# A change to a kernel

A Trainium2 kernel in raw Bass. Each change is traced through the code before it is run; then its result is given, and at the end why.

## The inputs

From the reference program:

~~~python
kernel_name = 'mk_xattn_seq_d4_seqx_r8_8b941d'
~~~

The reference program's inputs, by name, type and shape:

~~~text
x: float32 [8, 256, 256]
ctx_1024: float32 [8, 1601, 128]
pos_1xS: int32 [1, 256]
mask_BxS_ik0: int32 [8, 256]
mask_BxS2_bk0: bool [8, 1601]
L0_xattn_ln_in_w: float32 [256]
L0_xattn_ln_post_attn_w: float32 [256]
L0_xattn_ln_post_cross_w: float32 [256]
L0_xattn_v_qkv: float32 [256, 768]
L0_xattn_l_qkv: float32 [256, 768]
L0_xattn_v_dense: float32 [256, 256]
L0_xattn_l_dense: float32 [256, 256]
L0_xattn_cq_w: float32 [256, 128]
L0_xattn_ckv_w: float32 [128, 256]
L0_xattn_cdense_w: float32 [128, 256]
L0_xattn_v_gate: float32 [256, 688]
L0_xattn_v_up: float32 [256, 688]
L0_xattn_v_down: float32 [688, 256]
L0_xattn_l_gate: float32 [256, 688]
L0_xattn_l_up: float32 [256, 688]
L0_xattn_l_down: float32 [688, 256]
L1_xattn_ln_q_g: float32 [256]
L1_xattn_ln_q_b: float32 [256]
L1_xattn_Wq: float32 [256, 1024]
L1_xattn_Wkv: float32 [128, 2048]
L1_xattn_Wo: float32 [1024, 256]
L1_xattn_attn_gate: float32 [1]
L1_xattn_ln_ff_g: float32 [256]
L1_xattn_ln_ff_b: float32 [256]
L1_xattn_W1: float32 [256, 1024]
L1_xattn_W2: float32 [1024, 256]
L1_xattn_ff_gate: float32 [1]
L2_xattn_W_mem: float32 [256, 128]
L2_xattn_W_gate: float32 [256, 512]
L2_xattn_b_gate: float32 [256]
L2_xattn_norm_w: float32 [256]
L3_xattn_W_mem: float32 [256, 128]
L3_xattn_W_gate: float32 [256, 512]
L3_xattn_b_gate: float32 [256]
L3_xattn_norm_w: float32 [256]
~~~

## The kernel

This version passes the check below. Parts that the changes do not touch are left out, as marked.

~~~python
import numpy as np
import concourse.bass as bass
from concourse import mybir
from contextlib import ExitStack
F32, F32R, BF16 = mybir.dt.float32, mybir.dt.float32r, mybir.dt.bfloat16
I32, U8 = mybir.dt.int32, mybir.dt.uint8
ACT, ALU, AX = mybir.ActivationFunctionType, mybir.AluOpType, mybir.AxisListType
P = 128
B, S, D = 8, 256, 256
DC = D // P
C = 128
NK = 1601
KT = -(-NK // P)
KLAST = NK - (KT - 1) * P
NKP = NK + NK % 2
MW = -(-NKP // 4)
NC = 4
KCH = [(i * (NKP // 8 * 2), NKP // 8 * 2 if i < NC - 1 else NKP - i * (NKP // 8 * 2)) for i in range(NC)]
# ... lines 19 to 25 left out
class Phase:
# ... lines 27 to 40 left out
    def sb(self, name, shape, dt=F32):
        return self.stack.enter_context(self.nc.sbuf_tensor(f"{self.name}_{name}", shape, dt))
    def banks(self, name, n, width=512):
        return [self.stack.enter_context(self.nc.psum_tensor(f"{self.name}_{name}{k}", [P, width], F32))
                for k in range(n)]
# ... lines 46 to 280 left out
    def batch(b, p, last=False):
# ... lines 282 to 298 left out
def self_attention(nc, c, q_d, k_d, v_d, out_d):
    with Phase(nc, "self") as ph:
# ... lines 301 to 308 left out
        av, rsum, out = ph.sb("av", [P, S]), ph.sb("rsum", [P, S]), ph.sb("out", [P, 2, S])
        max_ps, s0_ps, s1_ps, av_ps, sum_ps = (ph.banks(n, m) for n, m in (("max", 2), ("s0", 2), ("s1", 1), ("av", 1), ("sum", 1)))
        loaded, stored = ph.sems2("loaded"), ph.sems2("stored")
        kr_ready, qd_ready, qdr_ready, max_ready, maxed, diag_ready = (
# ... lines 313 to 316 left out
        with nc.Block() as block:
# ... lines 318 to 403 left out
            def _(pe):
                prime(pe, max_ready, s0_ready, s1_ready, av_ready, sum_ready)
                def maxima(u, heads):
                    b, p, g, n = u
                    if 0 in heads:
                        pe.wait_ge(kr_ready, b + 1 + PRIME)
                        pe.wait_ge(qdr_ready, n + 1 + PRIME)
                    for j in heads:
                        pe.wait_ge(maxed, n * 4 + j - 1 + PRIME)
                        for t in range(2):
                            o = max_ps[j % 2][:, t * S:(t + 1) * S]
                            nc.tensor.matmul(o, qd_r[:, j, t * P:(t + 1) * P], k_r[:, p, g // 2], start=True, stop=False)
                            last = nc.tensor.matmul(o, c["ident_b"][:], c["causal"][:, t], start=False, stop=True)
                        last.then_inc(max_ready, 1)
                def scores(u, t):
                    b, p, g, n = u
                    lo = t * P
                    for h in range(2):
                        if t == 0:
                            o = s0_ps[h][:].rearrange("p (h s) -> p h s", h=2)
                        else:
                            o = s1_ps[0][:, h * 2 * P:(h + 1) * 2 * P].rearrange("p (h s) -> p h s", h=2)
                        two = slice(2 * h, 2 * h + 2)
                        nc.tensor.matmul(o, k[:, p, g // 2, t * P:(t + 1) * P], qd[:, g % 2, two, lo:S], start=True, stop=False)
                        nc.tensor.matmul(o[:, :, 0:P], c["ident_b"][:],
                                         c["causal_tb"][:, t, lo:lo + P].unsqueeze(1).to_broadcast([P, 2, P]),
                                         start=False, stop=False)
                        last = nc.tensor.matmul(o, c["ones_r"][:], diag[:, g % 2, two, lo:S], start=False, stop=True)
                    last.then_inc(s1_ready if t else s0_ready, 1)
# ... lines 433 to 777 left out
def cross_attention_0(nc, src, c, q_d, out_d):
    with Phase(nc, "cross0") as ph:
# ... lines 780 to 785 left out
        partmax, negmax = ph.sb("partmax", [P, 2, 2, 2, NC]), ph.sb("negmax", [P, 2, 4])
        diag = ph.sb("diag", [P, 4, S], F32R)
        probs = ph.sb("probs", [P, 4, 4, S])
        av, ln_sum = ph.sb("av", [P, S]), ph.sb("ln_sum", [P, S])
        rsum, out = ph.sb("rsum", [P, S]), ph.sb("out", [P, 2, S])
        m_ps, s_ps, av_ps = ph.banks("m", 2, 1024), ph.banks("s", 3), ph.banks("av", 1)[0]
# ... lines 792 to 795 left out
        max_ready, maxed, negmax_ready, diag_ready, shift_ready, shifted = (
            ph.sem(n) for n in ("max_ready", "maxed", "negmax_ready", "diag_ready", "shift_ready", "shifted"))
        s_ready, probs_ready, probs_used, av_copied, sum_ready, rsum_ready, out_ready = (
            ph.sem(n) for n in ("s_ready", "probs_ready", "probs_used", "av_copied", "sum_ready", "rsum_ready", "out_ready"))
        NM = 4 * NC
        ROWS = (slice(0, 64), slice(64, P))
        K_PAIR = ((0, NKP // 8 * 2), (NKP // 8 * 4, (NKP - NKP // 8 * 4) // 2))
# ... lines 803 to 817 left out
        with nc.Block() as block:
# ... lines 819 to 877 left out
            def _(act):
# ... lines 879 to 888 left out
                def values(u, i):
                    b, p, g, n = u
                    act.wait_ge(vp_ready, b * 2 + i + 1 + PRIME)
                    if i == 0:
                        counted(act, probs_used, (b - 1) * NG * KT)
                    full = KT - 1 - 8 if i else 8
                    last = nc.scalar.activation(
                        v[:, p, 8 * i:8 * i + full, :, 0:CHD],
                        m_ps[V_SET[i]][:, 0:full * C].rearrange("p (t h d) -> p t h d", t=full, h=NH), ACT.Copy)
                    if i:
                        last = nc.scalar.activation(
                            v[0:KLAST, p, KT - 1, :, 0:CHD],
                            m_ps[V_SET[i]][0:KLAST, full * C:(full + 1) * C].rearrange("p (h d) -> p h d", h=NH), ACT.Copy)
                    last.then_inc(cv_ready, 1)
                def exponentials(of_tile, r):
# ... lines 904 to 909 left out
                    nc.scalar.activation(probs[0:w, buf, 2 * r:2 * r + 2],
                                         s_ps[bank(of_tile, r)][0:w].rearrange("p (h s) -> p h s", h=2),
                                         ACT.Exp, scale=CHD ** -0.5).then_inc(probs_ready, 1)
                def copy_av(u):
                    b, p, g, n = u
                    act.wait_ge(probs_used, (n + 1) * KT + PRIME)
                    act.wait_ge(out_ready, n + PRIME)
                    nc.scalar.activation(av[:], av_ps[:, 0:S], ACT.Copy).then_inc(av_copied, 1)
# ... lines 918 to 969 left out
            def _(dve):
                prime(dve, k_ready, maxed, negmax_ready, shifted)
                def k_half(u, i, h):
                    b, p, g, n = u
                    k0, w = K_PAIR[i]
                    dve.wait_ge(k_high_ready, n * 4 + 2 * i + h + 1 + PRIME)
                    nc.vector.scalar_tensor_tensor(ks[:, g, k0 + h * w:k0 + (h + 1) * w], m_ps[K_SET[i]][:, h * 512:h * 512 + w],
                                                   c["low"][:, 1:2], k_high[:, i, h, 0:w], ALU.mult, ALU.add).then_inc(k_ready, 1)
                def maxima(u, q):
                    b, p, g, n = u
                    (jt, i), w = divmod(q, NC), KCH[q % NC][1]
                    if q == 0:
                        dve.wait_ge(negmax_ready, n * 2 - 1 + PRIME)
                    dve.wait_ge(max_ready, n * NM + q + 1 + PRIME)
                    if q == 8:
                        dve.wait_ge(negmax_ready, n * 2 + PRIME)
                    nc.vector.tensor_reduce(partmax[:, :, jt // 2, jt % 2, i:i + 1], m_pair(M_SET[q], w), AX.X, ALU.max
                                            ).then_inc(maxed, 1)
                def negative_maxima(u, j):
                    b, p, g, n = u
                    dve.wait_ge(maxed, n * NM + 8 * j + 8 + PRIME)
# ... lines 991 to 993 left out
                def add_shift(u):
                    b, p, g, n = u
                    dve.wait_ge(shift_ready, n + 1 + PRIME)
                    nc.vector.tensor_tensor(qd[:, g].rearrange("p j s -> p (j s)"), m_ps[SHIFT_SET][:, 0:2 * S],
                                            qd[:, g].rearrange("p j s -> p (j s)"), ALU.add).then_inc(shifted, 1)
# ... lines 999 to 1035 left out
            def _(pe):
                prime(pe, kp_ready, vp_ready, max_ready, shift_ready, s_ready, probs_used, sum_ready)
                pe.wait_ge(w_ready, 32)
                def k_chunk(u, i, h):
                    b, p, g, n = u
                    k0, w = K_PAIR[i]
# ... lines 1042 to 1054 left out
                def maxima(u, q):
                    b, p, g, n = u
                    (jt, i), (k0, w) = divmod(q, NC), KCH[q % NC]
                    j, t = divmod(jt, 2)
                    if q == 0:
                        pe.wait_ge(k_ready, (n + 1) * 4 + PRIME)
                        pe.wait_ge(q_loaded[g % 2], (b * 2 + g // 2 + 1) * 64)
                    for r in range(2):
                        last = nc.tensor.matmul(m_ps[M_SET[q]][:, r * 512:r * 512 + w], qd[ROWS[r], g, j, t * P:(t + 1) * P],
                                                ks[ROWS[r], g, k0:k0 + w], start=True, stop=True)
                    last.then_inc(max_ready, 1)
# ... lines 1066 to 1072 left out
                def scores(of_tile):
                    (b, p, g, n), t = of_tile
                    w = width(t)
                    if t == 0:
                        pe.wait_ge(shifted, n + 1 + PRIME)
                    for r in range(2):
                        k = g * KT * 2 + 2 * t + r
                        pe.wait_ge(probs_ready, b * NG * KT * 2 + (k - 2 if k > 2 else (-1, 0, 0)[k]) + PRIME)
                        nc.tensor.matmul(s_ps[bank(of_tile, r)][0:w], ks[ROWS[r], g, t * P:t * P + w], qd[ROWS[r], g],
                                         start=True, stop=True).then_inc(s_ready, 1)
                def values(of_tile):
                    (b, p, g, n), t = of_tile
                    w = width(t)
                    pe.wait_ge(probs_ready, (n * KT + t + 1) * 2 + PRIME)
                    if t == 0:
                        pe.wait_ge(cv_ready, (b + 1) * 2 + PRIME)
                        pe.wait_ge(av_copied, n + PRIME)
                    for j in range(4):
                        last = nc.tensor.matmul(av_ps[32 * j:32 * j + 32, 0:S], v[0:w, p, t, 4 * g + j],
                                                probs[0:w, (g * KT + t) % 4, j], start=(t == 0), stop=(t == KT - 1))
                    last.then_inc(probs_used, 1)
                def max_item(nxt, after, q):
# ... lines 1095 to 1097 left out
                    if q == 4:
                        pe.wait_ge(maxed, done + 4 + PRIME)
# ... lines 1100 to 1109 left out
                    else:
                        pe.wait_ge(maxed, done + SAME_SET[q] + PRIME)
                    maxima(nxt, q)
                def max_after_item(nxt, after, q):
                    if q == 3:
                        pe.wait_ge(shifted, nxt[3] + 1 + PRIME)
                    else:
                        pe.wait_ge(maxed, (after[3] * NM + 2 if q == 2 else nxt[3] * NM + 15 + q) + PRIME)
                    maxima(after, q)
                def ahead(u):
# ... lines 1120 to 1129 left out
                    for q in range(NM):
                        if q < 2:
                            pe.wait_ge(cv_ready, q + 1 + PRIME)
                        else:
                            pe.wait_ge(maxed, SAME_SET[q] + PRIME)
                        maxima(u, q)
                    pe.wait_ge(maxed, NM + PRIME)
                    shift(u)
                    for q in range(4):
                        if q == 3:
                            pe.wait_ge(maxed, NM + 1 + PRIME)
                        else:
                            pe.wait_ge(shifted, 1 + PRIME)
                            pe.wait_ge(maxed, NM + q + PRIME)
# ... lines 1144 to 1147 left out
                def step(u, nxt):
                    b, p, g, n = u
                    after = nxt and following(nxt, NG)
                    for t in range(1, KT + 1):
# ... lines 1152 to 1156 left out
                        if nxt and t == shift_at:
                            pe.wait_ge(maxed, (after[3] * NM + 1 if after else (n + 1) * NM + 15) + PRIME)
# ... lines 1159 to 1161 left out
                        if after and t in k_at:
                            pe.wait_ge(maxed, (n + 1) * NM + (5 if k_at[t] == 0 else 11) + PRIME)
# ... lines 1164 to 1170 left out
                        if nxt and nxt[2] == 0 and t == v_at:
                            for i in range(2):
                                pe.wait_ge(maxed, (n + 1) * NM + 8 + i + PRIME)
# ... lines 1174 to 1178 left out
                    if after:
                        pe.wait_ge(maxed, after[3] * NM + 3 + PRIME)
                    elif nxt:
                        pe.wait_ge(maxed, (n + 2) * NM + PRIME)
                    else:
                        pe.wait_ge(ln_ready, n + PRIME)
                    nc.tensor.matmul(m_ps[SUM_SET][:, 0:S], c["sum8"][:], av[:], start=True, stop=True).then_inc(sum_ready, 1)
# ... lines 1186 to 1189 left out
def cross_attention_1(nc, src, c, masked_d, q_d, out_d):
    with Phase(nc, "cross1") as ph:
# ... lines 1192 to 1197 left out
        partmax, negmax = ph.sb("partmax", [P, 4, NC]), ph.sb("negmax", [P, 4])
        diag = ph.sb("diag", [P, 2, S], F32R)
        bias = ph.sb("bias", [P, 2, KT])
        NPB = 8
        probs, acc = ph.sb("probs", [P, NPB, 2, S]), ph.sb("acc", [P, 2, 2, S])
        ln_sum = ph.sb("ln_sum", [P, S])
        av, rsum, out = ph.sb("av", [P, S]), ph.sb("rsum", [P, S]), ph.sb("out", [P, 2, S])
        s_ps, r_ps, av_ps = ph.banks("s", 2, 1024), ph.banks("r", 3), ph.banks("av", 1)[0]
# ... lines 1206 to 1209 left out
        max_ready, maxed, negmax_ready, diag_ready, shift_ready, shifted = (
            ph.sem(n) for n in ("max_ready", "maxed", "negmax_ready", "diag_ready", "shift_ready", "shifted"))
        s_ready, probs_ready, probs_used, added, av_copied, sum_ready, rsum_ready, out_ready = (
            ph.sem(n) for n in ("s_ready", "probs_ready", "probs_used", "added", "av_copied", "sum_ready", "rsum_ready", "out_ready"))
        NM = 4 * NC
        EARLY = 2 * PRIME
        ROWS = (slice(0, 64), slice(64, P))
        SETS = [range(t, min(t + 2, KT)) for t in range(0, KT, 2)]
        NS = len(SETS)
# ... lines 1219 to 1235 left out
        with nc.Block() as block:
# ... lines 1237 to 1266 left out
            def _(pool):
# ... lines 1268 to 1272 left out
                def add(u, t):
                    b, p, g, n = u
                    w = width(t)
                    pool.wait_ge(probs_ready, n * KT + t + 1 + PRIME)
                    if t == 1:
                        pool.wait_ge(sum_ready, n - 1 + PRIME)
                    else:
                        pool.wait_ge(added, n * (KT - 1) + t - 1 + EARLY)
                    slot = g * KT + t
                    left = probs[:, (slot - 1) % NPB] if t == 1 else acc[0:w, g % 2]
                    nc.gpsimd.tensor_tensor(acc[0:w, g % 2], left, probs[0:w, slot % NPB], ALU.add).then_inc(added, 1)
                def result(u):
# ... lines 1285 to 1288 left out
                    nc.gpsimd.tensor_tensor(out[:, g % 2], av[:], rsum[:], ALU.mult).then_inc(out_ready, 1)
# ... lines 1290 to 1305 left out
            def _(act):
                act.preload_act_table_set(EXP_LN)
                prime(act, kh_ready, v_ready, probs_ready, av_copied, ln_ready, rsum_ready)
                def k_high(u, i):
                    b, p, g, n = u
                    k0, w = KCH[i]
                    act.wait_ge(kp_ready, n * NC + i + 1 + PRIME)
                    counted(act, s_ready, (n - 2) * NS + SETS_READ[i])
                    nc.scalar.activation(k_hi[:, g % 2, k0:k0 + w], r_ps[K_BANK[i]][:, 0:w], ACT.Copy).then_inc(kh_ready, 1)
# ... lines 1315 to 1322 left out
                def exponential(u, t):
                    b, p, g, n = u
                    w, number, s = width(t), n * KT + t, t // 2
                    if t == 0 and g == 0:
                        act.wait_ge(bias_ready, b + 1)
                    act.wait_ge(s_ready, n * NS + s + 1 + PRIME)
                    act.wait_ge(probs_used, number - NPB + 1 + EARLY)
                    act.wait_ge(added, n * (KT - 1) + (t - NPB + 1 if t < NPB else max(t - NPB, 1)) + EARLY)
                    src_ = s_ps[(g * NS + s) % 2][0:w].rearrange("p (h x) -> p h x", h=2)[:, :, t % 2 * S:t % 2 * S + S]
                    nc.scalar.activation(probs[0:w, (g * KT + t) % NPB], src_, ACT.Exp,
                                         scale=XHD ** -0.5, bias=bias[0:w, p, t:t + 1]).then_inc(probs_ready, 1)
                def copy_av(u):
                    b, p, g, n = u
                    act.wait_ge(probs_used, (n + 1) * KT + EARLY)
                    act.wait_ge(out_ready, n + PRIME)
                    nc.scalar.activation(av[:], av_ps[:, 0:S], ACT.Copy).then_inc(av_copied, 1)
# ... lines 1339 to 1355 left out
                def slot(u, nxt, s):
# ... lines 1357 to 1364 left out
                    elif nxt:
                        for t in SETS[0]:
                            exponential(nxt, t)
                    if after and s in k_at:
                        k_high(after, k_at[s])
                    if s < NS - 1:
                        for hb, t, j in made:
                            v_tile(hb, t, V_BANK[j])
                    if s == NS - 1:
                        copy_av(u)
                def step(u, nxt):
                    for s in range(1, NS):
# ... lines 1377 to 1385 left out
            def _(dve):
                prime(dve, k_ready, qh_ready, maxed, negmax_ready, diag_ready, shifted)
                def queries(u):
                    b, p, g, n = u
                    if g == 0:
                        counted(dve, probs_ready, (b - 1) * NP * KT)
                        nc.vector.tensor_scalar(bias[:, p], c["key_bias"][:, b, :], 1.0, None, ALU.mult).then_inc(bias_ready, 1)
                    dve.wait_ge(q_loaded[g % 2], (b * (NP // 2) + g // 2 + 1) * 16)
                    counted(dve, s_ready, (n - 1) * NS)
                    dve.wait_ge(q_ready, n - 1 + PRIME)
                    nc.vector.tensor_copy(q_hi[:, g % 2], qp[:, g % 2]).then_inc(qh_ready, 1)
                def k_low(u, i):
                    b, p, g, n = u
                    k0, w = KCH[i]
                    dve.wait_ge(kh_ready, n * NC + i + 1 + PRIME)
                    nc.vector.tensor_tensor(k_lo[:, g % 2, k0:k0 + w], r_ps[K_BANK[i]][:, 0:w],
                                            k_hi[:, g % 2, k0:k0 + w], ALU.subtract).then_inc(k_ready, 1)
                def maxima(u, q):
                    b, p, g, n = u
                    i, th = divmod(q, 4)
                    m = th % 2 * 2 + th // 2
                    if q == 0:
                        dve.wait_ge(negmax_ready, n + PRIME)
                    dve.wait_ge(max_ready, n * NM + q + 1 + PRIME)
                    nc.vector.tensor_reduce(partmax[:, m, i:i + 1], r_ps[MAX_BANK[q]][:, 0:KCH[i][1]], AX.X, ALU.max
                                            ).then_inc(maxed, 1)
                def diagonals(u):
                    b, p, g, n = u
                    dve.wait_ge(maxed, (n + 1) * NM + PRIME)
                    dve.wait_ge(diag_ready, n + PRIME)
                    nc.vector.tensor_reduce(negmax[:], partmax[:], AX.X, ALU.max, negate=True).then_inc(negmax_ready, 1)
# ... lines 1417 to 1425 left out
                def ahead(u):
                    second = following(u, NP)
                    queries(u)
                    for i in range(NC):
                        k_low(u, i)
                    for q in range(NM):
                        maxima(u, q)
# ... lines 1433 to 1435 left out
                    for i in range(NC):
                        k_low(second, i)
                def step(u, nxt):
# ... lines 1439 to 1442 left out
                    for q in range(0, 12):
                        maxima(nxt, q)
                    if after:
                        k_low(after, 0)
                    for q in range(12, 16):
                        maxima(nxt, q)
# ... lines 1449 to 1458 left out
            def _(pe):
                prime(pe, kp_ready, vp_ready, max_ready, shift_ready, s_ready, probs_used, probs_used, sum_ready)
                pe.wait_ge(w_ready, 32)
                def k_chunk(u, i):
                    b, p, g, n = u
                    k0, w = KCH[i]
                    if i == 0:
                        pe.wait_ge(loaded[p], half(b, p) * 32 + 32)
                    nc.tensor.matmul(r_ps[K_BANK[i]][:, 0:w], wk[:, g], cm[:, p, k0:k0 + w], start=True, stop=True
# ... lines 1468 to 1474 left out
                def maxima(u, q):
                    b, p, g, n = u
                    (i, th), (k0, w) = divmod(q, 4), KCH[q // 4]
                    t, h = divmod(th, 2)
                    if q % 4 == 0:
                        pe.wait_ge(kh_ready, n * NC + i + 1 + PRIME)
                    if q == 0:
                        pe.wait_ge(qh_ready, n + 1 + PRIME)
                    nc.tensor.matmul(r_ps[MAX_BANK[q]][:, 0:w], q_hi[ROWS[h], g % 2, t * P:(t + 1) * P],
                                     k_hi[ROWS[h], g % 2, k0:k0 + w], start=True, stop=True).then_inc(max_ready, 1)
# ... lines 1485 to 1491 left out
                def scores(u, s):
                    b, p, g, n = u
                    x = g % 2
                    pe.wait_ge(probs_ready, n * KT + (2 * s - 2 if s else -1) + PRIME)
                    if s == 0:
                        pe.wait_ge(shifted, n + 1 + PRIME)
                        pe.wait_ge(q_ready, n + 1 + PRIME)
                        pe.wait_ge(k_ready, (n + 1) * NC + PRIME)
                    for t in SETS[s]:
                        w, keys = width(t), slice(t * P, t * P + width(t))
                        o = [s_ps[(g * NS + s) % 2][0:w, h * 512 + t % 2 * S:h * 512 + t % 2 * S + S] for h in range(2)]
                        for h in range(2):
                            nc.tensor.matmul(o[h], k_hi[ROWS[h], x, keys], q_hi[ROWS[h], x], start=True, stop=False)
                        for h in range(2):
                            nc.tensor.matmul(o[h], k_hi[ROWS[h], x, keys], q_lo[ROWS[h], x], start=False, stop=False)
                        for h in range(2):
                            nc.tensor.matmul(o[h], k_lo[ROWS[h], x, keys], q_hi[ROWS[h], x], start=False, stop=False)
                        for h in range(2):
                            last = nc.tensor.matmul(o[h], c["ones_r"][ROWS[h], 0:w], shf[ROWS[h], x], start=False, stop=True)
                    last.then_inc(s_ready, 1)
                def values(u, s):
                    b, p, g, n = u
                    for t in SETS[s]:
                        w = width(t)
                        pe.wait_ge(probs_ready, n * KT + t + 1 + PRIME)
                        if t == 0:
                            pe.wait_ge(v_ready, (b * 2 + g // 4 + 1) * KT + PRIME)
                            pe.wait_ge(av_copied, n + PRIME)
                        for h in range(2):
                            d0 = g % 4 * P + h * XHD
                            last = nc.tensor.matmul(av_ps[h * XHD:(h + 1) * XHD, 0:S], v[0:w, g // 4, t, d0:d0 + XHD],
                                                    probs[0:w, (g * KT + t) % NPB, h], start=(t == 0), stop=(t == KT - 1))
                        last.then_inc(probs_used, 1)
                def sums(u):
                    b, p, g, n = u
                    pe.wait_ge(added, (n + 1) * (KT - 1) + EARLY)
                    for h in range(2):
                        last = nc.tensor.matmul(r_ps[SUM_BANK][h * XHD:(h + 1) * XHD, 0:S], c["ones"][:, 0:XHD], acc[:, g % 2, h],
                                                start=True, stop=True)
                    last.then_inc(sum_ready, 1)
                def ahead(u):
                    second = following(u, NP)
                    for i in range(NC):
# ... lines 1535 to 1544 left out
                    for q in range(NM):
                        if q > 2:
                            pe.wait_ge(maxed, MAX_FREED[q] + PRIME)
                        maxima(u, q)
                    pe.wait_ge(maxed, NM + PRIME)
                    shift(u)
                    for i in range(NC):
                        if i == 1:
                            pe.wait_ge(shifted, 1 + PRIME)
                        if i == 3:
                            pe.wait_ge(k_ready, NC + 1 + PRIME)
                        k_chunk(second, i)
                    scores(u, 0)
                MAX_FREED = {3: 1, 4: 3, 5: 4, 6: 2, 7: 5, 8: 7, 9: 8, 10: 6, 11: 9, 12: 11, 13: 12, 14: 10, 15: 13}
                def max_pair(u, nxt, j, before):
                    n = nxt[3]
                    for q in (2 * j, 2 * j + 1):
                        if q == 0:
                            pe.wait_ge(k_ready, n * NC + 3 + PRIME)
# ... lines 1564 to 1569 left out
                        elif q == 2:
                            pe.wait_ge(k_ready, n * NC + 4 + PRIME)
                        else:
                            pe.wait_ge(maxed, n * NM + MAX_FREED[q] + PRIME)
# ... lines 1574 to 1577 left out
                        if q == 14 and following(nxt, NP):
                            pe.wait_ge(k_ready, (n + 1) * NC + 1 + PRIME)
                        maxima(nxt, q)
                def value_item(u, nxt, hb, t, j):
                    if j < 2:
                        pe.wait_ge(maxed, nxt[3] * NM + (6, 15)[j] + PRIME)
                    elif j == 3:
                        pe.wait_ge(shifted, nxt[3] + 1 + PRIME)
                    elif following(nxt, NP):
                        pe.wait_ge(k_ready, (nxt[3] + 1) * NC + 3 + PRIME)
                    v_tile(hb, t, V_BANK[j])
                def key_item(u, after, i):
                    n = after[3] - 1
                    if i < 3:
                        pe.wait_ge(maxed, n * NM + (10, 14, 16)[i] + PRIME)
# ... lines 1593 to 1595 left out
                def slot(u, nxt, s, before):
# ... lines 1597 to 1599 left out
                    if s == NS - 1:
                        for hb, t, j in value_tiles(u, s):
                            value_item(u, nxt, hb, t, j)
                    if s + 1 < NS:
                        scores(u, s + 1)
                    elif nxt:
                        scores(nxt, 0)
                    if nxt and s < 4:
                        max_pair(u, nxt, 2 * s + 1, before)
                    if nxt and s == 5:
                        if after:
                            pe.wait_ge(k_ready, after[3] * NC + 2 + PRIME)
# ... lines 1612 to 1614 left out
                    if s < NS - 1:
                        for hb, t, j in value_tiles(u, s):
                            value_item(u, nxt, hb, t, j)
                    values(u, s)
                    if s == 0 and before:
                        if nxt:
                            pe.wait_ge(maxed, nxt[3] * NM + 2 + PRIME)
                        sums(before)
                def step(u, nxt):
                    for s in range(1, NS):
# ... lines 1625 to 1633 left out
def feed_forward(nc, src, c, name, x_d, normed_d, w_in, w_out, out_d, silu, gate=None, w_proj=None, proj_d=None,
# ... lines 1635 to 1637 left out
    with Phase(nc, name) as ph:
# ... lines 1639 to 1647 left out
        in_ps, out_ps, pr_ps = ph.banks("in", 4), ph.banks("out", 2), ph.banks("pr", 1)
# ... lines 1649 to 1655 left out
        with nc.Block() as block:
# ... lines 1657 to 1734 left out
            def _(dve):
# ... lines 1736 to 1759 left out
                def step(u, nxt):
# ... lines 1761 to 1770 left out
                    if gate is not None:
                        nc.vector.scalar_tensor_tensor(out[:, p], src_, gate, x[:, p], ALU.mult, ALU.add).then_inc(out_ready, 1)
                    else:
                        nc.vector.tensor_tensor(out[:, p], src_, x[:, p], ALU.add).then_inc(out_ready, 1)
# ... lines 1775 to 1814 left out
                        pe.wait_ge(pr_copied, b + PRIME)
                        for k in range(DC):
                            last = nc.tensor.matmul(pr_ps[0][:, 0:S], wp[:, k], out[:, p, k], start=(k == 0), stop=(k == DC - 1))
                        last.then_inc(pr_ready, 1)
                units(pe, 1, hidden, step)
def memory_layers(nc, src, c, q_d, x_d, out_d):
# ... lines 1821 to 1827 stand in the diff
        ct, cn = ph.sb("ct", [P, 4, NKP]), ph.sb("cn", [P, 4, KT, C])
        ct_r = ph.sb("ct_r", [P, 4, NKP], F32R)
        q2, q2_r = ph.sb("q2", [P, 4, S]), ph.sb("q2_r", [P, 2, S], F32R)
        q3, q3_r = ph.sb("q3", [P, 4, S]), ph.sb("q3_r", [P, 4, S], F32R)
        x5, x6 = ph.sb("x5", [P, 4, DC, S]), ph.sb("x6", [P, 4, DC, S])
        wm, wg = ph.sb("wm", [P, 2, D]), ph.sb("wg", [P, 2, 2 * DC, D])
# ... lines 1834 to 1846 stand in the diff
        rounded, max_ready, maxed, negmax_ready, diag_ready = (
            ph.sem(n) for n in ("rounded", "max_ready", "maxed", "negmax_ready", "diag_ready"))
        s_ready, probs_ready, probs_used, added, av_copied = (
            ph.sem(n) for n in ("s_ready", "probs_ready", "probs_used", "added", "av_copied"))
        sum_ready, ln_ready, rsum_ready, mem_ready, mcp_ready, mc_ready, gp_ready, e_ready = (
            ph.sem(n) for n in ("sum_ready", "ln_ready", "rsum_ready", "mem_ready", "mcp_ready", "mc_ready", "gp_ready", "e_ready"))
# ... lines 1853 to 1859 left out
        def wait(eng, sem, n):
            if n > 0:
                eng.wait_ge(sem, n)
# ... lines 1863 to 1866 left out
        with nc.Block() as block:
            @block.sync
            def _(sp):
                def load_keys(b):
                    if b >= 4:
                        wait(sp, probs_used, (AT[3, b - 4] + 1) * NS)
                    sp.dma_start(ct[:, b % 4], src["ctx_t"][b]).then_inc(keys_loaded[b % 4], 16)
                    sp.dma_start(q2[:, b % 4], q_d[b]).then_inc(keys_loaded[b % 4], 16)
                def load_values(b):
                    if b >= 4:
                        wait(sp, f_ready, AT[2, b - 4] + 1)
                    sp.dma_start(cn[:, b % 4], src["ctx_n"][b]).then_inc(values_loaded[b % 4], 16)
# ... lines 1879 to 1899 left out
            def _(pool):
                def add(j, s):
                    n, w = j * NS + s, width(SLOTS[s][-1])
                    m = len(SLOTS[s])
                    pool.wait_ge(probs_ready, n + 1)
                    if s == 1:
# ... lines 1906 to 1913 stand in the diff
                    wait(pool, mcp_ready, j - 1)
                    nc.gpsimd.tensor_tensor(mem[:, j % 2], av[:], rsum[:], ALU.mult).then_inc(mem_ready, 1)
                def fuse(j):
                    layer, b = ORDER[j]
                    x = x5 if layer == 2 else x6
                    pool.wait_ge(g_ready, j + 1)
# ... lines 1920 to 1922 left out
                    wait(pool, out_ready, j - 1)
                    pool.wait_ge(values_loaded[b % 4], 32 * (b // 4 + 1))
                    nc.gpsimd.tensor_tensor(f[:, j % 2], gm[:], x[:, b % 4], ALU.add).then_inc(f_ready, 1)
                    pool.wait_ge(f_ready, j + 1)
                    wait(pool, var_ready, j)
                    nc.gpsimd.tensor_tensor(sq[:], f[:, j % 2], f[:, j % 2], ALU.mult).then_inc(sq_ready, 1)
                for j in range(NI + 3):
                    a, h1, h2 = item(j), item(j - 1), item(j - 2)
                    if a is not None:
                        add(a, 1)
                    if h1 is not None:
# ... lines 1934 to 1945 stand in the diff
                act.wait_ge(b_ready, 2)
                def round_keys(j):
                    layer, b = ORDER[j]
                    act.wait_ge(keys_loaded[b % 4], 32 * (b // 4 + 1))
                    if b >= 4:
                        wait(act, max_ready, (AT[3, b - 4] + 1) * NM)
                    wait(act, max_ready, (j - 1) * NM)
                    nc.scalar.activation(q2_r[:, j % 2], q2[:, b % 4], ACT.Copy)
                    nc.scalar.activation(ct_r[:, b % 4], ct[:, b % 4], ACT.Copy).then_inc(rounded, 1)
# ... lines 1955 to 1966 stand in the diff
                    wait(act, mem_ready, j)
                    nc.scalar.activation(av[:], av_ps[:, 0:S], ACT.Copy).then_inc(av_copied, 1)
                def inverse_sum(j):
                    act.wait_ge(sum_ready, j + 1)
                    nc.scalar.activation(ln_sum[:], g1_ps[:, 0:S], ACT.Ln).then_inc(ln_ready, 1)
                    act.wait_ge(ln_ready, j + 1)
                    wait(act, mem_ready, j)
                    nc.scalar.activation(rsum[:], ln_sum[:], ACT.Exp, scale=-1.0).then_inc(rsum_ready, 1)
                def inverse_root(j):
# ... lines 1976 to 1978 left out
                    wait(act, out_ready, j)
                    nc.scalar.activation(rs[:], ln_var[:], ACT.Exp, scale=-0.5).then_inc(rs_ready, 1)
                def copy_context(j):
                    act.wait_ge(mcp_ready, j + 1)
                    wait(act, gp_ready, j - 1)
                    wait(act, gm_ready, j - 1)
                    nc.scalar.activation(mc[:, j % 2], g0_ps[:].rearrange("p (m s) -> p m s", m=DC), ACT.Copy).then_inc(mc_ready, 1)
                def gate(j):
                    act.wait_ge(gp_ready, j + 1)
                    wait(act, e1_ready, j)
                    for m in range(DC):
                        last = nc.scalar.activation(e[:, m], g1_ps[:, m * S:(m + 1) * S], ACT.Exp, scale=-1.0,
                                                    bias=neg_b[:, ORDER[j][0] - 2, m:m + 1])
                    last.then_inc(e_ready, 1)
                def copy_query(j):
                    b = ORDER[j][1]
                    act.wait_ge(pr_ready, projected(j))
                    if b >= 4:
                        wait(act, s_ready, (AT[3, b - 4] + 1) * NS)
                    nc.scalar.activation(q3_r[:, b % 4], g1_ps[:, 0:S], ACT.Copy)
                    nc.scalar.activation(q3[:, b % 4], g1_ps[:, 0:S], ACT.Copy).then_inc(pr_copied, 1)
                round_keys(0)
                for j in range(NI + 3):
# ... lines 2002 to 2031 stand in the diff
                    nc.vector.tensor_scalar(neg_b[:, k], c[layers[k] + "_bgate"][:], -1.0, None, ALU.mult).then_inc(b_ready, 1)
                def maxima(j, m):
# ... lines 2034 to 2040 stand in the diff
                    wait(dve, diag_ready, j)
                    nc.vector.tensor_reduce(negmax[:], partmax[:], AX.X, ALU.max, negate=True).then_inc(negmax_ready, 1)
                    dve.wait_ge(negmax_ready, j + 1)
                    wait(dve, s_ready, (j - 1) * NS)
                    for m in range(2):
# ... lines 2046 to 2048 left out
                def result(j):
# ... lines 2050 to 2052 left out
                    if layer == 2:
                        if b >= 4:
                            wait(dve, f_ready, AT[3, b - 4] + 1)
                        o = x6[:, b % 4]
                    else:
                        n = finished(j) - 1
                        wait(dve, stored[n % 2], n // 2 * 16)
# ... lines 2060 to 2064 left out
                def sigmoid(j):
                    dve.wait_ge(e_ready, j + 1)
                    wait(dve, g_ready, j)
                    nc.vector.tensor_scalar(e1[:], e[:], BIG, 1.0, ALU.min, ALU.add).then_inc(e1_ready, 1)
                    dve.wait_ge(e1_ready, j + 1)
                    wait(dve, gm_ready, j)
                    nc.vector.reciprocal(g[:], e1[:]).then_inc(g_ready, 1)
                for m in range(NM):
                    maxima(0, m)
                diagonals(0)
                for j in range(NI + 3):
# ... lines 2076 to 2080 left out
                    if n is not None:
                        for m in range(NM):
                            maxima(n, m)
                        diagonals(n)
            @block.tensor
            def _(pe):
                def maxima(j, m):
                    layer, b = ORDER[j]
                    k0, w = KCH[m % NC]
                    if m == 0:
# ... lines 2091 to 2115 stand in the diff
                    if s == 0:
                        pe.wait_ge(values_loaded[b % 4], 32 * (b // 4 + 1))
# ... lines 2118 to 2130 stand in the diff
                    pe.wait_ge(mem_ready, j + 1)
                    wait(pe, lnv_ready, j - 1)
                    for m in range(DC):
                        last = nc.tensor.matmul(g0_ps[:, m * S:(m + 1) * S], wm[:, k, m * P:(m + 1) * P], mem[:, j % 2],
                                                start=True, stop=True)
                    last.then_inc(mcp_ready, 1)
                def gate(j, m):
                    layer, b = ORDER[j]
                    x = x5 if layer == 2 else x6
                    if m == 0:
                        pe.wait_ge(ln_ready, j + 1)
                        wait(pe, pr_copied, projected(j - 2))
# ... lines 2143 to 2147 left out
                    for k in range(2 * DC):
                        rhs = x[:, b % 4, k] if k < DC else mc[:, j % 2, k - DC]
                        last = nc.tensor.matmul(g1_ps[:, m * S:(m + 1) * S], wg[:, layer - 2, k, m * P:(m + 1) * P], rhs,
# ... lines 2151 to 2159 left out
                def project(j):
# ... lines 2161 to 2163 left out
                    for k in range(DC):
                        last = nc.tensor.matmul(g1_ps[:, 0:S], wp[:, k], x6[:, b % 4, k], start=(k == 0), stop=(k == DC - 1))
                    last.then_inc(pr_ready, 1)
                for m in range(NM):
                    maxima(0, m)
                scores(0, 0)
                pe.wait_ge(w_ready, 5 * 16)
                for j in range(NI + 3):
                    a, n, h1, h2, h3 = item(j), item(j + 1), item(j - 1), item(j - 2), item(j - 3)
                    if a is not None:
                        scores(a, 1)
# ... lines 2175 to 2226 stand in the diff
        return nc.dram_tensor("d_" + name, shape, dt, kind="Internal").ap()
    with ExitStack() as ctx:
        def keep(name, shape, dt=F32):
            return ctx.enter_context(nc.sbuf_tensor("c_" + name, shape, dt))
        c = {"ident": keep("ident", [P, P]), "ones": keep("ones", [P, P]), "rot": keep("rot", [P, P]),
             "headmask": keep("headmask", [P, P // SHD]), "causal_t": keep("causal_t", [P, 2, S]),
# ... lines 2233 to 2277 left out
def _inputs(inputs):
# ... lines 2279 to 2328 left out
    a["c_ident"], a["c_ones"] = eye, np.ones((P, P), f32)
# ... lines 2330 to 2374 left out
~~~

## The check

Each version is built for the chip and then run in the instruction-level simulator with its race detector on. The run must end, and the outputs must be finite and agree with the reference within bounds. A version can fail by a data race, a semaphore race, a deadlock, NaN or inf, wrong values, a read of memory that it has not written, or a refusal by the build. The simulator fills memory that was never written with NaN and refuses most reads of bytes that still belong to an earlier tile.

## Change 1, to the kernel above

~~~diff
--- before.py
+++ after.py
@@ -1821,7 +1821,7 @@
     ORDER = [(2, b) for b in range(4)] + [(3, b) for b in range(4)] + [(2, b) for b in range(4, B)] + [(3, b) for b in range(4, B)]
     NI = len(ORDER)
     AT = {item: j for j, item in enumerate(ORDER)}
-    SLOTS = [range(t, min(t + 2, KT)) for t in range(0, KT, 2)]
+    SLOTS = [range(t, min(t + 4, KT)) for t in range(0, KT, 4)]
     NS = len(SLOTS)
     NM = 2 * NC
     with Phase(nc, "mem") as ph:
@@ -1834,13 +1834,13 @@
         wp, neg_b = ph.sb("wp", [P, DC, C]), ph.sb("neg_b", [P, 2, DC])
         partmax, negmax = ph.sb("partmax", [P, 2, NC]), ph.sb("negmax", [P, 2])
         diag = ph.sb("diag", [P, 2, S], F32R)
-        probs, acc = ph.sb("probs", [P, 4, 2, S]), ph.sb("acc", [P, 2, 2, S])
+        probs, acc = ph.sb("probs", [P, 2, 4, S]), ph.sb("acc", [P, 2, 4, S])
         av, ln_sum, rsum = (ph.sb(n, [P, S]) for n in ("av", "ln_sum", "rsum"))
         mem, mc = ph.sb("mem", [P, 2, S]), ph.sb("mc", [P, 2, DC, S])
         e, e1, g, gm = (ph.sb(n, [P, DC, S]) for n in ("e", "e1", "g", "gm"))
         f, sq = ph.sb("f", [P, 2, DC, S]), ph.sb("sq", [P, DC, S])
         ln_var, rs, out = ph.sb("ln_var", [P, S]), ph.sb("rs", [P, S]), ph.sb("out", [P, 2, DC, S])
-        s_ps, max_ps, av_ps = ph.banks("s", 3), ph.banks("max", 2), ph.banks("av", 1)[0]
+        s_ps, max_ps, av_ps = ph.banks("s", 2, 1024), ph.banks("max", 1)[0], ph.banks("av", 1)[0]
         g0_ps, g1_ps = ph.banks("g0", 1)[0], ph.banks("g1", 1)[0]
         keys_loaded, values_loaded = ([ph.sem(f"{n}{k}") for k in range(4)] for n in ("keys_loaded", "values_loaded"))
         w_ready, b_ready, stored = ph.sem("w_ready"), ph.sem("b_ready"), ph.sems2("stored")
@@ -1906,8 +1906,8 @@
                         wait(pool, sum_ready, j - 1)
                     else:
                         pool.wait_ge(added, j * (NS - 1) + s - 1)
-                    left = probs[:, (n - 1) % 4] if s == 1 else acc[0:w, j % 2, 0:m]
-                    nc.gpsimd.tensor_tensor(acc[0:w, j % 2, 0:m], left, probs[0:w, n % 4, 0:m], ALU.add).then_inc(added, 1)
+                    left = probs[:, (n - 1) % 2] if s == 1 else acc[0:w, j % 2, 0:m]
+                    nc.gpsimd.tensor_tensor(acc[0:w, j % 2, 0:m], left, probs[0:w, n % 2, 0:m], ALU.add).then_inc(added, 1)
                 def context(j):
                     pool.wait_ge(rsum_ready, j + 1)
                     pool.wait_ge(av_copied, j + 1)
@@ -1934,12 +1934,10 @@
                         context(h1)
                     if a is not None:
                         add(a, 2)
-                        add(a, 3)
                     if h2 is not None:
                         fuse(h2)
                     if a is not None:
-                        for s in range(4, NS):
-                            add(a, s)
+                        add(a, 3)
             @block.scalar
             def _(act):
                 act.preload_act_table_set(EXP_LN)
@@ -1955,12 +1953,12 @@
                 def exponential(j, s):
                     n, m, w = j * NS + s, len(SLOTS[s]), width(SLOTS[s][-1])
                     act.wait_ge(s_ready, n + 1)
-                    wait(act, probs_used, n - 3)
-                    if s >= 4:
-                        act.wait_ge(added, j * (NS - 1) + max(s - 4, 1))
+                    wait(act, probs_used, n - 1)
+                    if s >= 2:
+                        act.wait_ge(added, j * (NS - 1) + max(s - 2, 1))
                     elif j:
-                        act.wait_ge(added, (j - 1) * (NS - 1) + s + 3)
-                    nc.scalar.activation(probs[0:w, n % 4, 0:m], s_ps[n % 3][0:w, 0:m * S].rearrange("p (t s) -> p t s", t=m),
+                        act.wait_ge(added, (j - 1) * (NS - 1) + s + 2)
+                    nc.scalar.activation(probs[0:w, n % 2, 0:m], s_ps[n % 2][0:w, 0:m * S].rearrange("p (t s) -> p t s", t=m),
                                          ACT.Exp, scale=D ** -0.5).then_inc(probs_ready, 1)
                 def copy_av(j):
                     act.wait_ge(probs_used, (j + 1) * NS)
@@ -2002,30 +2000,26 @@
                     a, n, h1, h3 = item(j), item(j + 1), item(j - 1), item(j - 3)
                     if h1 is not None:
                         copy_av(h1)
-                    if a is not None:
-                        exponential(a, 0)
                     if h3 is not None:
                         inverse_root(h3)
                     if a is not None:
-                        exponential(a, 1)
+                        exponential(a, 0)
                     if h1 is not None:
                         inverse_sum(h1)
                     if n is not None and ORDER[n][0] == 2:
                         round_keys(n)
                     if a is not None:
-                        exponential(a, 2)
-                        exponential(a, 3)
+                        exponential(a, 1)
                     if h1 is not None:
                         copy_context(h1)
                     if h3 is not None and ORDER[h3][0] == 2:
                         copy_query(h3)
                     if a is not None:
-                        exponential(a, 4)
-                        exponential(a, 5)
+                        exponential(a, 2)
                     if h1 is not None:
                         gate(h1)
                     if a is not None:
-                        exponential(a, 6)
+                        exponential(a, 3)
             @block.vector
             def _(dve):
                 for k in range(2):
@@ -2034,7 +2028,7 @@
                     if m == 0:
                         wait(dve, negmax_ready, j)
                     dve.wait_ge(max_ready, j * NM + m + 1)
-                    nc.vector.tensor_reduce(partmax[:, m // NC, m % NC:m % NC + 1], max_ps[m % 2][:, 0:KCH[m % NC][1]], AX.X, ALU.max
+                    nc.vector.tensor_reduce(partmax[:, m // NC, m % NC:m % NC + 1], max_ps[:, 0:KCH[m % NC][1]], AX.X, ALU.max
                                             ).then_inc(maxed, 1)
                 def diagonals(j):
                     dve.wait_ge(maxed, (j + 1) * NM)
@@ -2091,25 +2085,25 @@
                         pe.wait_ge(rounded, projected(j))
                         if layer == 3:
                             pe.wait_ge(pr_copied, projected(AT[2, b]))
-                    wait(pe, maxed, j * NM + m - 1)
+                    wait(pe, maxed, j * NM + m)
                     q_r = q2_r[:, j % 2] if layer == 2 else q3_r[:, b % 4]
-                    nc.tensor.matmul(max_ps[m % 2][:, 0:w], q_r[:, m // NC * P:(m // NC + 1) * P], ct_r[:, b % 4, k0:k0 + w],
+                    nc.tensor.matmul(max_ps[:, 0:w], q_r[:, m // NC * P:(m // NC + 1) * P], ct_r[:, b % 4, k0:k0 + w],
                                      start=True, stop=True).then_inc(max_ready, 1)
                 def scores(j, s):
                     layer, b = ORDER[j]
                     q = q2[:, b % 4] if layer == 2 else q3[:, b % 4]
                     n = j * NS + s
-                    wait(pe, probs_ready, n - 2)
+                    wait(pe, probs_ready, n - 1)
                     if s == 0:
                         pe.wait_ge(keys_loaded[b % 4], 32 * (b // 4 + 1))
                         pe.wait_ge(diag_ready, j + 1)
                     for k, t in enumerate(SLOTS[s]):
                         w = width(t)
-                        o = s_ps[n % 3][0:w, k * S:(k + 1) * S]
+                        o = s_ps[n % 2][0:w, k * S:(k + 1) * S]
                         nc.tensor.matmul(o, ct[:, b % 4, t * P:t * P + w], q, start=True, stop=False)
                         last = nc.tensor.matmul(o, c["ones_r"][:, 0:w], diag[:, j % 2], start=False, stop=True)
                     last.then_inc(s_ready, 1)
-                def values(j, s):
+                def values(j, nxt, s):
                     b = ORDER[j][1]
                     n = j * NS + s
                     pe.wait_ge(probs_ready, n + 1)
@@ -2118,13 +2112,15 @@
                         wait(pe, av_copied, j)
                     for k, t in enumerate(SLOTS[s]):
                         w = width(t)
-                        last = nc.tensor.matmul(av_ps[:, 0:S], cn[0:w, b % 4, t], probs[0:w, n % 4, k], start=(t == 0), stop=(t == KT - 1))
+                        last = nc.tensor.matmul(av_ps[:, 0:S], cn[0:w, b % 4, t], probs[0:w, n % 2, k], start=(t == 0), stop=(t == KT - 1))
+                        if nxt is not None and s in (1, 2) and k in (0, 2):
+                            maxima(nxt, 3 * s - 3 + k // 2)
                     last.then_inc(probs_used, 1)
                 def sums(j):
                     pe.wait_ge(added, (j + 1) * (NS - 1))
                     wait(pe, e_ready, j)
-                    for k in range(2):
-                        last = nc.tensor.matmul(g1_ps[:, 0:S], c["ones"][:], acc[:, j % 2, k], start=(k == 0), stop=(k == 1))
+                    for k in range(4):
+                        last = nc.tensor.matmul(g1_ps[:, 0:S], c["ones"][:], acc[:, j % 2, k], start=(k == 0), stop=(k == 3))
                     last.then_inc(sum_ready, 1)
                 def context(j):
                     k = ORDER[j][0] - 2
@@ -2175,52 +2171,34 @@
                     if h1 is not None:
                         sums(h1)
                     if a is not None:
-                        values(a, 0)
-                        scores(a, 2)
-                        values(a, 1)
-                        scores(a, 3)
+                        values(a, n, 0)
                     if h1 is not None:
                         context(h1)
+                    if a is not None:
+                        scores(a, 2)
                     if h3 is not None and ORDER[h3][0] == 2:
                         project(h3)
                     if a is not None:
-                        values(a, 2)
+                        values(a, n, 1)
                     if n is not None:
-                        maxima(n, 0)
-                    if a is not None:
-                        scores(a, 4)
-                    if n is not None:
-                        maxima(n, 1)
+                        maxima(n, 2)
                     if h1 is not None:
                         gate(h1, 0)
                     if a is not None:
-                        values(a, 3)
-                    if n is not None:
-                        maxima(n, 2)
-                    if a is not None:
-                        scores(a, 5)
-                    if n is not None:
-                        maxima(n, 3)
+                        scores(a, 3)
+                        values(a, n, 2)
                     if h1 is not None:
                         gate(h1, 1)
-                    if a is not None:
-                        values(a, 4)
-                    if n is not None:
-                        maxima(n, 4)
-                    if a is not None:
-                        scores(a, 6)
                     if n is not None:
                         maxima(n, 5)
                     if a is not None:
-                        values(a, 5)
+                        values(a, n, 3)
                     if n is not None:
                         maxima(n, 6)
-                        maxima(n, 7)
                     if h2 is not None:
                         variance(h2)
-                    if a is not None:
-                        values(a, 6)
                     if n is not None:
+                        maxima(n, 7)
                         scores(n, 0)
 def build(nc, src, out):
     def scratch(name, shape, dt=F32):
~~~

### Trace

1. The diff, hunk by hunk.
 - `SLOTS`: groups of 4 tiles instead of 2. With KT = 13 they are 0-3, 4-7, 8-11 and 12, so NS goes 7 → 4.
 - Buffers: `probs` [P,2,4,S], `acc` [P,2,4,S]; `s_ps` two tensors of 1024, `max_ps` one bank.
 - Pool: probs index modulo 2; per item add 1, context, add 2, fuse, add 3.
 - ACT: `exponential` waits and slots modulo 2; four exponentials in a new order.
 - DVE: `maxima` reads the single bank.
 - PE: `maxima` waits `maxed` one higher, `scores` waits `n - 1`, `values` takes `nxt` and issues maxima inside its chain, `sums` takes four slices, and the main loop is reordered.

2. Space. PSUM: 1024 fp32 are 4 KiB, so `s` takes 4 banks; max, av, g0 and g1 take one each: 8, exactly all. SBUF: probs stays 8192 bytes and acc grows 4096 to 8192. The printed tensors of this phase come to about 164 KiB; the constants are partly left out, so a total cannot be formed. Against 208 KiB usable, some 44 KiB remain for them, and the growth is small.

3. PSUM shapes. Does a `scores` output cross a bank? `k * S` gives 0, 256, 512, 768; each 256-column output stays within one 512-column bank. In one bank, k=1 starts with `start=True` after k=0's pair has finished, so the cleared bits belong to a closed group. The Trainium skill's PSUM page says such a clear touches bits, not data. Max chunks are 400, 400, 400 and 402 wide: within one bank. `exponential` reads up to 1024 columns, both banks of its own tensor.

4. Does a maximum inside the `values` chain spoil the accumulation? It writes `max_ps`, another bank than `av_ps`, so its clear does not reach it. `last` belongs to `values`; the nested call does not rebind it, and `last.then_inc(probs_used, 1)` sits on the group's last matmul. Indices `3 * s - 3 + k // 2`: s=1 gives 0, 1; s=2 gives 3, 4. The loop adds 2, 5, 6, 7. PE order is 0,1,2,3,4,5,6,7, matching the DVE loop.

5. `max_ps` reuse. `wait(pe, maxed, j * NM + m)` requires every earlier reduction. Item 1, m=3 waits for 11: reductions 0..7 of item 0 and 0..2 of item 1. PE and DVE are never on the bank together.

6. `s_ps` reuse. Group n uses tensor n%2, last read by exponential n-2. `wait(pe, probs_ready, n - 1)` means exponentials 0..n-2 are complete. For n=2, probs_ready ≥ 1. Closed.

7. `probs` reuse, PE side: `wait(act, probs_used, n - 1)` covers values 0..n-2. Closed.
 Pool side: NS-1 = 3 adds per item, add (j,s) being number 3j+s. Exponential (j,2) overwrites (j,0), read by add 1: wait 3j+1. (j,3) overwrites (j,1), also read by add 1: wait 3j+max(1,1). (j,0) overwrites (j-1,2): wait 3(j-1)+2. (j,1) overwrites (j-1,3): wait 3(j-1)+3. All exact.

8. `acc`. Add 1 takes left = probs slot (n-1)%2 with shape [128,4,256], right the same, and writes all four slices. Add 2 uses m=4, w=128; add 3 uses m=1, w=65, giving [65,1,256] throughout. So are all slices written before `sums`? Add 1 writes them, and `pe.wait_ge(added, (j + 1) * (NS - 1))` waits for all three. Pool's read and overwrite of `acc` after its own previous add is ordered by `pool.wait_ge(added, j * (NS - 1) + s - 1)`. For reuse, `wait(pool, sum_ready, j - 1)` covers item j-2. Group 3 leaves partitions 65..127 of probs stale, but readers use `0:w`. The four-slice sum starts at k=0 and stops at k=3.

9. Other uses of NS. `load_keys` waits `(AT[3, b - 4] + 1) * NS`: for b=4, 5·4 = 20, all of item 4's value groups. `copy_av`, `copy_query` and `diagonals` scale likewise. `diagonals(n)` waits (n-1)·4 before overwriting diag[n%2], last read by item n-2. Closed.

10. Deadlock, middle trip j. PE begins `scores(a,1)`, then `sums(h1)`: add (h1,3) follows exponential (h1,3), the end of the previous ACT trip. ACT: `copy_av(h1)` needs values (h1,3), done; `inverse_root(h3)` needs the previous trip's variance, which stands before `scores(n,0)` there. Exponential (a,0) follows, then `inverse_sum(h1)` after `sums`, `round_keys(n)` needing maxima only through item a-1, and exponential (a,1).
 PE `values(a,0)` needs exponential (a,0). `context(h1)` needs Pool's context, behind add 1, which needs exponential (a,1): reached without PE beyond `sums`. ACT's `copy_context(h1)` then passes, and `scores(a,2)` follows on PE.

11. Does the earlier maximum 0 close a cycle at the layer change? At j=3, n=4 is layer 3 and waits `pr_copied` for item 0. PE has already issued `project(h3)` with h3=0. ACT reaches `copy_query(0)` after `copy_context(2)` and before exponential (3,2), needing nothing PE issues after that maximum. `project` needs `result(0)`, fed by the early `inverse_root(0)`. Closed as far as printed; lines 2162-2163 are left out.

12. Maximum (n,1) now waits for DVE's maximum (n,0) before PE's `gate(h1,1)`. Could DVE sit in a sigmoid of h1 there? The call arguments are in lines 2076-2080, left out. The old order already had `maxima(n, 2)`, waiting for `maxed` n·8+1, ahead of `gate(h1, 1)`; a sigmoid of h1 ahead of the DVE maxima would have hung that version, while `e_ready` for h1 needs both gate halves. So that DVE prefix cannot depend on this trip's gate. An h2 sigmoid has its `e_ready` from the previous ACT trip.

13. Rest of the trip. PE `gate(h1,0)` needs `copy_query(h3)`, present. `scores(a,3)` needs exponential (a,1). `values(a,2)` needs exponential (a,2), which needs values (a,0) and add 1. `gate(h1,1)` then frees ACT's gate, followed by exponential (a,3), needed by `values(a,3)` only afterwards. `variance(h2)` needs Pool's fuse behind add 2: ready. `scores(n,0)` needs exponential (a,2) and DVE's diagonals after maximum 7.

14. Ends. Prologue: maxima 0..7 of item 0 alternate with DVE's `maxima(0, m)` loop; `scores(0,0)` and `scores(0,1)` wait for probs_ready of at most 0. Last item: n is None, so `nxt is not None` skips nested maxima and `values` completes. Drain trips contain only h1, h2, h3 work in the same relative order on ACT and PE: sums, context, gate halves, variance. The order of g0/g1 users is therefore unchanged.

15. Weighing. Buffer counts, waits and shapes agree with the two-deep ring, and the queue orders close without a cycle. The riskiest new access is the overwrite of the two-slot probs by ACT; `wait(act, probs_used, n - 1)` with the `added` waits closes it. The residual risk is in left-out lines around `project`, `variance` and the DVE step. The forecast is a pass.

Verdict before the run: it passes the check (chance of passing: 88 in 100).

### Result

The version passed the check. It also gave the right result on a Trainium2 chip.

## Why change 1 passed

A near version deadlocked:

~~~text
DeadlockException: Deadlock detected!
simulate(): machine quiescent with 13 timeline(s) still parked — deadlock:
  Core 0: ACT waits for PE, PE waits for ACT.
  The program has branches, so an instruction said to be still to come may never run.
  Core 0: ACT is stuck at I-34102 (EventSemaphore, just before kernel.py:1983): mem_mcp_ready (Sem126) is 2 and must be >= 3. PE I-35496 (Matmult, kernel.py:2130) would add 1, but comes 7 instructions after I-35487, where PE is stuck; 13 more instructions would add to it.
  Core 0: PE is stuck at I-35487 (EventSemaphore, just before kernel.py:2090): mem_pr_copied (Sem140) is 0 and must be >= 1. ACT I-34106 (Activation, kernel.py:1997) would add 1, bu
~~~

From that version to this one:

~~~diff
--- before.py
+++ after.py
@@ -2114,6 +2114,6 @@
                         w = width(t)
                         last = nc.tensor.matmul(av_ps[:, 0:S], cn[0:w, b % 4, t], probs[0:w, n % 2, k], start=(t == 0), stop=(t == KT - 1))
-                        if nxt is not None and k in (1, 3):
-                            maxima(nxt, 2 * s + k // 2)
+                        if nxt is not None and s in (1, 2) and k in (0, 2):
+                            maxima(nxt, 3 * s - 3 + k // 2)
                     last.then_inc(probs_used, 1)
                 def sums(j):
@@ -2181,4 +2181,6 @@
                     if a is not None:
                         values(a, n, 1)
+                    if n is not None:
+                        maxima(n, 2)
                     if h1 is not None:
                         gate(h1, 0)
@@ -2189,7 +2191,9 @@
                         gate(h1, 1)
                     if n is not None:
-                        maxima(n, 6)
+                        maxima(n, 5)
                     if a is not None:
                         values(a, n, 3)
+                    if n is not None:
+                        maxima(n, 6)
                     if h2 is not None:
                         variance(h2)
~~~

Fewer, larger groups leave PE few places to issue the next item's maxima, so the easiest break is the layer change: at a=3, n=4 is the first layer 3 item, and its maximum 0 meets `pe.wait_ge(pr_copied, projected(AT[2, b]))`, a wait for the copied query of item 0.

The passing version nests maxima only under `s in (1, 2) and k in (0, 2)`. The first is therefore issued in `values(a, n, 1)`, after `context(h1)` and `project(h3)`. ACT can pass `copy_context(2)` and reach `copy_query(0)`.

The near version used `k in (1, 3)` with `2 * s + k // 2`, so `values(a, n, 0)` already issued maxima 0 and 1, before `context(h1)`. The message shows that cycle. PE is stuck at I-35487, `mem_pr_copied` 0 where 1 is needed. ACT is stuck at I-34102, `mem_mcp_ready` 2 where 3 is needed. Matmult I-35496, likely in `context(2)`, comes 7 instructions after PE's stop, and ACT's I-34106, the `copy_query` activation, would have raised `pr_copied`.

The deciding rule comes from code and message: each engine stops at an unmet wait in its own stream, so the wait must follow whatever the other engine needs to satisfy it.

The trace in hindsight. The forecast was right. Step 11 decided it: it took a=3, n=4, placed `project(h3)` before the maximum and `copy_query(0)` after `copy_context(2)`, and found the path free of a cycle. The near version's message confirms that this was the real danger.

Step 15 named the two-slot `probs` overwrite as riskiest, while the near run failed at the wait on `pr_copied`; its `probs` waits are the same code.

Steps 11 and 12 leaned on left-out lines, the body of `project` and the DVE calls before the maxima; the pass settles that neither hangs in the simulator, and the chip run gave the right result. Step 2 could not total SBUF; the build settles that it fits.

To carry over. When a change moves a next item's work earlier inside another stage's loop, take the first item whose wait differs, here the layer change, and check that everything the other engine must pass before that signal is already issued ahead of the wait.
